# A change to a kernel

A Trainium2 kernel in raw Bass. Each change is traced through the code before it is run; then its result is given, and at the end why.

## The inputs

From the reference program:

~~~python
kernel_name = 'mk_xattn_seq_d1_seqx_r4_661fa9'
~~~

The reference program's inputs, by name, type and shape:

~~~text
x: float32 [32, 256, 256]
ctx_768: float32 [32, 256, 192]
L0_xattn_Wq1: float32 [256, 1024]
L0_xattn_Wk1: float32 [256, 1024]
L0_xattn_Wv1: float32 [256, 1024]
L0_xattn_Wo1: float32 [1024, 256]
L0_xattn_bo1: float32 [256]
L0_xattn_Wq2: float32 [256, 1024]
L0_xattn_Wk2: float32 [192, 1024]
L0_xattn_Wv2: float32 [192, 1024]
L0_xattn_Wo2: float32 [1024, 256]
L0_xattn_bo2: float32 [256]
L0_xattn_Wp: float32 [256, 2048]
L0_xattn_bp: float32 [2048]
L0_xattn_W2: float32 [1024, 256]
L0_xattn_b2: float32 [256]
L0_xattn_g1: float32 [256]
L0_xattn_be1: float32 [256]
L0_xattn_g2: float32 [256]
L0_xattn_be2: float32 [256]
L0_xattn_g3: float32 [256]
L0_xattn_be3: float32 [256]
~~~

## The kernel

This version passes the check below. Parts that the changes do not touch are left out, as marked.

~~~python
from contextlib import ExitStack
import concourse.bass as bass
from concourse import mybir
F32 = mybir.dt.float32
F32R = mybir.dt.float32r
ALU = mybir.AluOpType
ACT = mybir.ActivationFunctionType
AX_X = mybir.AxisListType.X
P = 128
DIM = 256
KT = DIM // P
SEQ = 256
TT = SEQ // P
HEADS = 16
DHEAD = 64
INNER = HEADS * DHEAD
PAIRS = HEADS // 2
CTX = 192
FF = 4 * DIM
EPS = 1e-5
SCALE = DHEAD ** -0.5
HEAD_ROWS = (slice(0, DHEAD), slice(DHEAD, P))
RING = 4
SCORES, EXPS, NORMED, TURNED, LOADED, WEIGHTED, PROJECTED = 1, 2, 3, 4, 6, 6, 8
QUAD = 32
QUADS = P // QUAD
TURN = 2 * TT * TT * QUAD
TURN_CONTEXT, TURN_H = 2, 4
V_COLS = INNER // 4
FIRST, LOOP, LAST, DRAIN, SEAM = range(5)
SELF, CROSS = range(2)
def counts(c):
    return not isinstance(c, int) or c > 0
def sequences(nc, eng, n, step):
    def sequence(b, part, stage):
        for p in range(0, PAIRS, 2):
            step(b, p, part, stage)
# ... lines 38 to 41 left out
    sequence(n - 1, LAST, SELF)
    sequence(n, SEAM, CROSS)
    with nc.Fori(n + 1, 2 * n - 1, engines=[eng.engine], hint_back_edge=True) as b:
        sequence(b, LOOP, CROSS)
    sequence(2 * n - 1, LAST, CROSS)
    for p in range(0, PROJECTED, 2):
        step(2 * n, p, DRAIN, CROSS)
def ahead(part, stage):
    return part in (FIRST, LOOP, SEAM) or part == LAST and stage == SELF
def stage_ahead(part, stage):
    return CROSS if part == LAST else stage
def stage_behind(part, stage):
    return SELF if part == SEAM else stage
def split_turn(b, part, stage):
    if isinstance(b, int) and b == 1:
        return 0
    if part == LAST and stage == SELF:
        return 1
    return 2 if part == SEAM else None
def alive(part, p, lag):
    return p >= lag if part == FIRST else p < lag if part == DRAIN else True
def make_identity(nc, pool, ident, made):
    pool.memset(ident[:], 0.0).then_inc(made, 1)
    pool.wait_ge(made, 1)
    pool.affine_select(out=ident[:], in_=ident[:], compare_op=ALU.not_equal, fill=1.0, base=0,
                       pattern=[[-1, P]], channel_multiplier=1).then_inc(made, 1)
WEIGHTS = ("wq", "wk", "wv", "wo")
W_COLS = KT * INNER
CROSS_HIGH = {(0, 0): ("wq", 0), (0, 2): ("wk", 0), (0, 4): ("wk", 1), (0, 6): ("wv", 0),
              (1, 0): ("wq", 1), (1, 2): ("wv", 1), (1, 4): ("wo", 0), (2, 0): ("wo", 1)}
CROSS_LOW_DVE = {(0, 4): ("wq", 0), (1, 4): ("wq", 1)}
CROSS_LOW_POOL = {(0, 4): ("wk", 0), (0, 6): ("wk", 1), (1, 0): ("wv", 0), (1, 4): ("wv", 1),
                  (2, 0): ("wo", 0), (2, 4): ("wo", 1)}
LOW_PARTS = (1, 2)
class AttentionWeights:
    def __init__(self, buffer, loaded, hi_ready, lo_ready, sources):
        self.w_hi, self.w_lo, self.w_raw = buffer
        self.loaded, self.hi_ready, self.lo_ready = loaded, hi_ready, lo_ready
        self.sources = dict(zip(WEIGHTS, sources))
    def columns(self, w):
        i = WEIGHTS.index(w)
        return slice(i * W_COLS, (i + 1) * W_COLS)
    def hi(self, w):
        return self.w_hi[:, self.columns(w)]
    def lo(self, w):
        return self.w_lo[:, self.columns(w)]
    def raw(self, w):
        return self.w_raw[:, self.columns(w)]
    def count(self, w):
        return 48 if self.sources[w].shape[0] == CTX else 16
    def load(self, sp):
        for w, src in self.sources.items():
            dst = self.raw(w)
            if src.shape[0] == CTX:
                sp.dma_start(dst[:, 0:INNER], src[0:P, :]).then_inc(self.loaded[w], 16)
                sp.dma_start(dst[0:CTX - P, INNER:], src[P:CTX, :]).then_inc(self.loaded[w], 16)
                sp.dma_start(dst[CTX - P:P, INNER:], src[P:CTX, :]).then_inc(self.loaded[w], 16)
            else:
                sp.dma_start(dst.rearrange("p (k n) -> p k n", n=src.shape[1]),
                             src.rearrange("(k p) n -> p k n", p=P)).then_inc(self.loaded[w], 16)
    def split_high(self, act, w):
        act.wait_ge(self.loaded[w], self.count(w))
        act.activation(self.hi(w), self.raw(w), ACT.Copy,
                       scale=SCALE if w == "wq" else 1.0).then_inc(self.hi_ready[w], 1)
    def half(self, w, i):
        start = WEIGHTS.index(w) * W_COLS + i * (W_COLS // 2)
        return slice(start, start + W_COLS // 2)
    def split_high_half(self, act, w, i):
        act.wait_ge(self.loaded[w], self.count(w))
        c = self.half(w, i)
        act.activation(self.w_hi[:, c], self.w_raw[:, c], ACT.Copy,
                       scale=SCALE if w == "wq" else 1.0).then_inc(self.hi_ready[w], 1)
    def split_low_half(self, eng, w, i):
        eng.wait_ge(self.hi_ready[w], i + 1)
        c = self.half(w, i)
        if w == "wq":
            eng.scalar_tensor_tensor(self.w_lo[:, c], self.w_raw[:, c], SCALE, self.w_hi[:, c].bitcast(F32),
                                     ALU.mult, ALU.subtract).then_inc(self.lo_ready[w], 1)
        else:
            eng.tensor_tensor(self.w_lo[:, c], self.w_raw[:, c], self.w_hi[:, c].bitcast(F32),
                              ALU.subtract).then_inc(self.lo_ready[w], 1)
    def split_low(self, eng, w):
        eng.wait_ge(self.hi_ready[w], 1)
        if w == "wq":
            eng.scalar_tensor_tensor(self.lo(w), self.raw(w), SCALE, self.hi(w).bitcast(F32),
                                     ALU.mult, ALU.subtract).then_inc(self.lo_ready[w], 1)
        else:
            eng.tensor_tensor(self.lo(w), self.raw(w), self.hi(w).bitcast(F32),
                              ALU.subtract).then_inc(self.lo_ready[w], 1)
WP_PARTS = 4
class FeedForwardWeights:
    def __init__(self, buffer, loaded, hi_ready, lo_ready, wp, w2):
        self.loaded, self.hi_ready, self.lo_ready, self.wp, self.w2 = loaded, hi_ready, lo_ready, wp, w2
        self.hi, self.lo, self.raw = (b[:, 0:3 * W_COLS] for b in buffer)
        self.hi_free, _, self.raw_free = (b[:, 3 * W_COLS:4 * W_COLS] for b in buffer)
        self.wp_hi, self.wp_lo, self.raw_wp = (b[:, 0:2 * W_COLS] for b in buffer)
        self.w2_hi, self.w2_lo, self.raw_w2 = (b[:, 2 * W_COLS:3 * W_COLS] for b in buffer)
    def load(self, sp, i):
        if i < KT:
            sp.dma_start(self.raw_wp.rearrange("p (k n) -> p k n", k=KT)[:, i],
                         self.wp[i * P:(i + 1) * P, :]).then_inc(self.loaded["wp"], 16)
        else:
            sp.dma_start(self.raw_w2.rearrange("p (k n) -> p k n", n=DIM),
                         self.w2.rearrange("(k p) n -> p k n", p=P)).then_inc(self.loaded["w2"], 16)
    def part(self, i):
        n = 2 * W_COLS // WP_PARTS
        return slice(i * n, (i + 1) * n) if i < WP_PARTS else slice(2 * W_COLS, 3 * W_COLS)
    def split_high(self, act, i):
        if i < WP_PARTS:
            act.wait_ge(self.loaded["wp"], 16 * KT)
        else:
            act.wait_ge(self.loaded["w2"], 16)
        c = self.part(i)
        act.activation(self.hi[:, c], self.raw[:, c], ACT.Copy).then_inc(self.hi_ready, 1)
    def split_low(self, eng, i):
        eng.wait_ge(self.hi_ready, i + 1)
        c = self.part(i)
        eng.tensor_tensor(self.lo[:, c], self.raw[:, c], self.hi[:, c].bitcast(F32),
                          ALU.subtract).then_inc(self.lo_ready, 1)
GROUP = 2
GT = GROUP * TT
GTOK = GROUP * SEQ
HT = FF // P
DOWN = 2
FF_TURN = GT * KT * QUAD
class FeedForward:
    def __init__(self, nc, es, weights, x_in, bp, b2, gamma, beta):
        def sem(name):
            return es.enter_context(nc.semaphore("ff_" + name))
        def kept(name, shape, dt):
            return es.enter_context(nc.sbuf_tensor("ff_" + name, shape, dt))
# ... lines 173 to 184 left out
        with ExitStack() as overlay:
            def sb(name, shape, dt):
                return overlay.enter_context(nc.sbuf_tensor("ff_" + name, shape, dt))
# ... lines 188 to 202 left out
        self.turns = nc.dram_tensor("ff_turns", [QUADS, QUAD, QUADS, FF_TURN], F32).ap()
# ... lines 204 to 215 left out
        self.h_hi_ready = sem("h_hi_ready")
        self.h_ready = sem("h_ready")
    def load_consts(self, nc, sp):
        bp, b2, gamma, beta = self.sources
        with nc.allow_non_contiguous_dma(reason="columns of 128 scales"):
            sp.dma_start(self.gamma_c[:], gamma.rearrange("(k p) -> p k", p=P)).then_inc(self.consts_loaded, 16)
            sp.dma_start(self.beta_c[:], beta.rearrange("(k p) -> p k", p=P)).then_inc(self.consts_loaded, 16)
            sp.dma_start(self.bp_c[:], bp.rearrange("(k p) -> p k", p=P)).then_inc(self.consts_loaded, 16)
        sp.dma_start(self.b2_row[:], b2.partition_broadcast(P)).then_inc(self.consts_loaded, 16)
    def load_first(self, sp):
        sp.dma_start(self.xt[:, 0], self.x[0].rearrange("(t p) d -> p t d", p=P)).then_inc(self.x_loaded[0], 16)
    def norm_stats(self, nc, dve, b, parity):
        dve.wait_ge(self.x_loaded[parity], 8 * (b - parity) + 16)
        for t in range(GT):
            nc.vector.bn_stats(self.stats[:, t], self.xt[:, parity, t]).then_inc(self.stats_ready, 1)
        dve.wait_ge(self.stats_ready, GT * (b + 1))
        nc.vector.memset(self.pause[:], 0.0)
        for t in range(GT):
            nc.vector.bn_aggr(self.meanvar[:, t], self.stats[:, t]).then_inc(self.meanvar_ready, 1)
        dve.wait_ge(self.meanvar_ready, GT * (b + 1))
        nc.vector.tensor_scalar(self.var_eps[:], self.meanvar[:, :, 1], EPS, None, ALU.add).then_inc(self.var_ready, 1)
    def norm_power(self, pool, b):
        pool.wait_ge(self.var_ready, b + 1)
        if counts(c := b):
            pool.wait_ge(self.xnorm_ready, c)
        pool.tensor_tensor(self.rstd[:], self.var_eps[:], self.minus_half[:], ALU.pow).then_inc(self.rstd_ready, 1)
    def norm_apply(self, nc, dve, b, parity):
        dve.wait_ge(self.rstd_ready, b + 1)
        if counts(b):
            dve.wait_ge(self.h_transposed, 1)
        for t in range(GT):
            last = nc.vector.tensor_scalar(self.xnorm[:, t], self.xt[:, parity, t], self.meanvar[:, t, 0:1],
                                           self.rstd[:, t:t + 1], ALU.subtract, ALU.mult)
        last.then_inc(self.xnorm_ready, 1)
    def turn(self, nc, dve, b):
        dve.wait_ge(self.xnorm_ready, b + 1)
        if counts(c := 16 * QUADS * (b - 1)):
            dve.wait_ge(self.turn_stored, c)
        nc.vector.transpose(self.blocks[:].rearrange("p (j a q) -> p a j q", j=QUADS, q=QUAD),
                            self.xnorm[:].rearrange("p t (k j q) -> p (t k) j q", j=QUADS, q=QUAD)
                            ).then_inc(self.turned, 1)
    def transpose_first(self, nc, pe, banks):
        pe.wait_ge(self.xnorm_ready, 1)
        for k in range(KT):
            for t in range(GT):
                last = nc.tensor.transpose(banks[k][:, t * P:(t + 1) * P], self.xnorm[:, t, k * P:(k + 1) * P],
                                           self.ident[:])
        last.then_inc(self.h_transposed, 1)
    def scale_first(self, act, banks):
        act.wait_ge(self.consts_loaded, 64)
        act.wait_ge(self.h_transposed, 1)
        for k in range(KT):
            last = act.activation(self.h_t[:, k], banks[k][:], ACT.Identity, bias=self.beta_c[:, k:k + 1],
                                  scale=self.gamma_c[:, k:k + 1])
        last.then_inc(self.h_t_ready, 1)
        act.wait_ge(self.h_t_ready, 1)
        act.activation(self.h_hi[:, 0], self.h_t[:], ACT.Copy).then_inc(self.h_hi_ready, 1)
    def low_first(self, nc, dve):
        dve.wait_ge(self.h_hi_ready, 1)
        nc.vector.tensor_tensor(self.h_lo[:, 0], self.h_t[:], self.h_hi[:, 0].bitcast(F32),
                                ALU.subtract).then_inc(self.h_ready, 1)
def attention(nc, tag, x_in, ctx_in, x_out, weights, bo, gamma, beta, ff, y_stored):
    n = x_in[SELF].shape[0]
    with ExitStack() as es:
        def sb(name, shape, dt):
            return es.enter_context(nc.sbuf_tensor(tag + name, shape, dt))
        def bank(name, banks=1):
            return es.enter_context(nc.psum_tensor(tag + name, [P, banks * 512], F32))
        def sem(name):
            return es.enter_context(nc.semaphore(tag + name))
# ... lines 286 to 290 left out
        ct = sb("ct", [P, TT, DIM], F32)
        c_t = sb("c_t", [P, KT, SEQ], F32)
        c_hi = sb("c_hi", [P, KT, SEQ], F32R)
        c_lo = sb("c_lo", [P, SEQ], F32R)
        ident, ff_w = ff.ident, ff.weights
# ... lines 296 to 317 left out
        turns = nc.dram_tensor(tag + "turns", [PAIRS, QUADS, QUAD, QUADS, TURN], F32).ap()
# ... lines 319 to 345 left out
        h_hi_ready = sem("h_hi_ready")
        h_ready = sem("h_ready")
        c_transposed = sem("c_transposed")
        c_t_ready = sem("c_t_ready")
        c_hi_ready = sem("c_hi_ready")
        c_packed_ready = sem("c_packed_ready")
        c_lo_ready = sem("c_lo_ready")
        qk_done = sem("qk_done")
        qk_hi_ready = sem("qk_hi_ready")
        qk_ready = sem("qk_ready")
        v_done = sem("v_done")
        v_ready = sem("v_ready")
        scores_done = sem("scores_done")
        neg_max_ready = sem("neg_max_ready")
        exps_done = sem("exps_done")
        inv_ready = sem("inv_ready")
        probs_ready = sem("probs_ready")
        turned = sem("turned")
        turn_stored = [sem("turn_stored0"), sem("turn_stored1")]
        turn_loaded = [sem(f"turn_loaded{i}") for i in range(RING)]
        pv_done = sem("pv_done")
        o_hi_ready = sem("o_hi_ready")
        o_ready = sem("o_ready")
        wo_done = sem("wo_done")
        y_added = sem("y_added")
        def rows(seq):
            return seq.rearrange("(t p) d -> p t d", p=P)
        def stored_count(b, q):
            return 16 * QUADS * (PAIRS // 2 * b + q // 2 + 1)
        block = es.enter_context(nc.Block())
        @block.sync
        def _(sp):
            def load_context(local):
                c = rows(ctx_in[local])
                sp.dma_start(ct[:, :, 0:CTX], c).then_inc(ctx_loaded, 16)
                sp.dma_start(ct[:, :, CTX:DIM], c[:, :, P:CTX]).then_inc(ctx_loaded, 16)
            def load_next(b, stage):
                local = b - n * stage
                sp.wait_ge(xnorm_ready, b)
                sp.dma_start(xt[:], rows(x_in[stage][local])).then_inc(x_loaded, 16)
                if stage == CROSS:
                    if counts(local):
                        sp.wait_ge(c_transposed, local)
                    load_context(local)
            def load_residual(b, stage):
                sp.dma_start(xres[:], rows(x_in[stage][b - n * stage])).then_inc(residual_loaded, 16)
            def store(b, stage):
                sp.wait_ge(y_added, b + 1)
                sp.dma_start(rows(x_out[stage][b - n * stage]), yout[:]).then_inc(y_stored, 16)
            def store_turn(b, p):
                s = PAIRS * b + p - TURNED
                slot = (p - TURNED) % PAIRS
                sp.wait_ge(turned, s + 1)
                for i in range(QUADS):
                    sp.dma_start(turns[slot, :, :, i].rearrange("j k n -> k j n"),
                                 blocks[QUAD * i:QUAD * (i + 1), slot % 2].rearrange("k (j n) -> k j n", j=QUADS)
                                 ).then_inc(turn_stored[slot % 2], 16)
            def load_turn(b, p):
                slot = (p - LOADED) % PAIRS
                sp.wait_ge(turn_stored[slot % 2], stored_count(b, p - LOADED))
                sp.dma_start(probs_t[:, slot % RING], turns[slot].rearrange("j k i n -> (j k) (i n)")
                             ).then_inc(turn_loaded[slot % RING], 16)
            def step(b, p, part, stage):
                for pair in (p, p + 1):
                    if alive(part, pair, LOADED):
                        load_turn(b, pair)
                if ahead(part, stage) and p == 0:
                    load_next(b + 1, stage_ahead(part, stage))
                for pair in (p, p + 1):
                    if alive(part, pair, TURNED):
                        store_turn(b, pair)
                if part == FIRST and p == 2:
                    weights[CROSS].load(sp)
                if part == SEAM and p >= 2:
                    sp.wait_ge(v_done, PAIRS // 2 * n)
                    sp.wait_ge(qk_done, PAIRS * n)
                    ff_w.load(sp, p // 2 - 1)
                if part in (LOOP, LAST, SEAM) and p == 6:
                    store(b - 1, stage_behind(part, stage))
                if part == SEAM and p == 0:
                    ff.load_consts(nc, sp)
                if part == DRAIN and p == 0:
                    ff.load_first(sp)
                if part != FIRST and p == 2:
                    if counts(c := 16 * (b - 1)):
                        sp.wait_ge(y_stored, c)
                    load_residual(b - 1, stage_behind(part, stage))
            sp.dma_start(xt[:], rows(x_in[SELF][0])).then_inc(x_loaded, 16)
            weights[SELF].load(sp)
            sequences(nc, sp, n, step)
            store(2 * n - 1, CROSS)
        @block.gpsimd
        def _(pool):
            make_identity(nc, pool, ident, ident_made)
            pool.memset(minus_half[:], -0.5).then_inc(half_made, 1)
            pool.memset(eps[:], EPS).then_inc(half_made, 1)
            pool.memset(ff.minus_half[:], -0.5).then_inc(half_made, 1)
            pool.wait_ge(half_made, 3)
            def norm_power(b):
                pool.wait_ge(meanvar_ready, TT * (b + 1))
                if counts(c := b):
                    pool.wait_ge(xnorm_ready, c)
                pool.tensor_tensor(var_eps[:], meanvar[:, :, 1], eps[:], ALU.add).then_inc(var_ready, 1)
                pool.wait_ge(var_ready, b + 1)
                pool.tensor_tensor(rstd[:], var_eps[:], minus_half[:], ALU.pow).then_inc(rstd_ready, 1)
            def norm_apply(b):
                pool.wait_ge(rstd_ready, b + 1)
                if counts(c := b):
                    pool.wait_ge(h_transposed, c)
                mean = meanvar[:, :, 0:1].to_broadcast([P, TT, DIM])
                pool.tensor_tensor(xnorm[:], xt[:], mean, ALU.subtract).then_inc(centred, 1)
                pool.wait_ge(centred, b + 1)
                pool.tensor_tensor(xnorm[:], xnorm[:], rstd[:].unsqueeze(2).to_broadcast([P, TT, DIM]),
                                   ALU.mult).then_inc(xnorm_ready, 1)
            def low_h(b):
                pool.wait_ge(h_hi_ready, b + 1)
                pool.tensor_tensor(h_lo[:], h_t[:], h_hi[:].bitcast(F32), ALU.subtract).then_inc(h_ready, 1)
            def low_context(local):
                pool.wait_ge(c_hi_ready, local + 1)
                pool.tensor_tensor(c_lo[:], c_t[:, 0], c_hi[:, 0].bitcast(F32), ALU.subtract).then_inc(c_lo_ready, 1)
            def residual(b, stage):
                pool.wait_ge(residual_loaded, 16 * (b + 1))
                bias = bo_row[:, stage].unsqueeze(1).to_broadcast([P, TT, DIM])
                pool.tensor_tensor(xres[:], xres[:], bias, ALU.add).then_inc(xres_ready, 1)
            def normalise(b, p):
                s = PAIRS * b + p - NORMED
                slot = (p - NORMED) % RING
                pool.wait_ge(inv_ready, s + 1)
                scale = row_inv[:, slot].unsqueeze(2).to_broadcast([P, 2 * TT, SEQ])
                tile = probs[:, slot % 2].rearrange("p h t k -> p (h t) k")
                pool.tensor_tensor(tile, tile, scale, ALU.mult).then_inc(probs_ready, 1)
            def step(b, p, part, stage):
                for pair in (p, p + 1):
                    if alive(part, pair, NORMED):
                        normalise(b, pair)
                if part != FIRST and p == 4:
                    residual(b - 1, stage_behind(part, stage))
                if ahead(part, stage) and p == 2:
                    norm_power(b + 1)
                    norm_apply(b + 1)
                if (split_turn(b, part, stage), p) in CROSS_LOW_POOL:
                    weights[CROSS].split_low_half(pool, *CROSS_LOW_POOL[split_turn(b, part, stage), p])
                if ahead(part, stage) and p == 6:
                    low_h(b + 1)
                    if stage_ahead(part, stage) == CROSS:
                        low_context(b + 1 - n)
                if part == DRAIN and p == 2:
                    ff.norm_power(pool, 0)
                if part == DRAIN and p in (2, 4):
                    for i in (p - 1, p):
                        ff_w.split_low(pool, i)
            norm_power(0)
            norm_apply(0)
            low_h(0)
            pool.wait_ge(h_ready, 1)
            weights[SELF].split_low(pool, "wo")
            pool.wait_ge(biases_loaded, 32)
            sequences(nc, pool, n, step)
        @block.scalar
        def _(act):
            with nc.allow_non_contiguous_dma(reason="columns of 128 scales"):
                for stage in (SELF, CROSS):
                    act.dma_start(gamma_c[:, stage], gamma[stage].rearrange("(k p) -> p k", p=P)
                                  ).then_inc(scales_loaded, 16)
                    act.dma_start(beta_c[:, stage], beta[stage].rearrange("(k p) -> p k", p=P)
                                  ).then_inc(scales_loaded, 16)
            for stage in (SELF, CROSS):
                act.dma_start(bo_row[:, stage], bo[stage].partition_broadcast(P)).then_inc(biases_loaded, 16)
            def exps(s, slot, h):
                act.wait_ge(neg_max_ready, s + 1)
                if counts(c := s - 1):
                    act.wait_ge(turned, c)
                for t in range(TT):
                    i = TT * h + t
                    last = act.activation(probs[:, slot % 2, h, t], scores[:, slot % 2, h, t], ACT.Exp,
                                          bias=neg_max[:, slot % 2, i:i + 1],
                                          accum_out=row_sum[:, slot, i:i + 1])
                last.then_inc(exps_done, 1)
            def scale_shift(b, stage):
                act.wait_ge(h_transposed, b + 1)
                if counts(c := b):
                    act.wait_ge(h_ready, c)
                for k in range(KT):
                    last = act.activation(h_t[:, k], ps_misc[:, k * SEQ:(k + 1) * SEQ], ACT.Identity,
                                          bias=beta_c[:, stage, k:k + 1],
                                          scale=gamma_c[:, stage, k:k + 1])
                last.then_inc(h_t_ready, 1)
            def high_h(b):
                act.wait_ge(h_t_ready, b + 1)
                if counts(c := PAIRS * b):
                    act.wait_ge(qk_done, c)
                if counts(c := PAIRS // 2 * b):
                    act.wait_ge(v_done, c)
                act.activation(h_hi[:], h_t[:], ACT.Copy).then_inc(h_hi_ready, 1)
            def high_context(b):
                act.wait_ge(c_t_ready, b - n + 1)
                if counts(c := PAIRS * b):
                    act.wait_ge(qk_done, c)
                if counts(c := PAIRS // 2 * b):
                    act.wait_ge(v_done, c)
                act.activation(c_hi[:], c_t[:], ACT.Copy).then_inc(c_hi_ready, 1)
            def copy_v(b, p):
                quarter = p // 2
                act.wait_ge(v_done, PAIRS // 2 * b + quarter + 1)
                if counts(c := PAIRS * (b - 1) + p + 2):
                    act.wait_ge(pv_done, c)
                act.activation(v[:, :, quarter * V_COLS:(quarter + 1) * V_COLS],
                               ps_misc[:].rearrange("p (t n) -> p t n", n=V_COLS), ACT.Copy).then_inc(v_ready, 1)
            def high_o(b, p):
                act.wait_ge(pv_done, PAIRS * b + p - PROJECTED + 2)
                act.activation(o_hi[:].rearrange("p s q -> p (s q)"), ps_o[:], ACT.Copy).then_inc(o_hi_ready, 1)
            def high_parts(g, p):
                act.wait_ge(qk_done, g + 1)
                if counts(c := g - 1):
                    act.wait_ge(scores_done, c)
                act.activation(qk_hi[:, p % 2], ps_qk[:], ACT.Copy).then_inc(qk_hi_ready, 1)
            def step(b, p, part, stage):
                g = PAIRS * b + p
                if alive(part, p, PROJECTED):
                    high_o(b, p)
                if part != DRAIN:
                    high_parts(g, p)
                    copy_v(b, p)
                if alive(part, p, EXPS):
                    for h in range(2):
                        exps(g - EXPS, (p - EXPS) % RING, h)
                if part != DRAIN:
                    if ahead(part, stage) and p == TURN_H:
                        scale_shift(b + 1, stage_ahead(part, stage))
                    if ahead(part, stage) and p == 6:
                        high_h(b + 1)
                        if stage_ahead(part, stage) == CROSS:
                            high_context(b + 1)
                    high_parts(g + 1, p + 1)
                if alive(part, p + 1, EXPS):
                    for h in range(2):
                        exps(g + 1 - EXPS, (p + 1 - EXPS) % RING, h)
                if (split_turn(b, part, stage), p) in CROSS_HIGH:
                    weights[CROSS].split_high_half(act, *CROSS_HIGH[split_turn(b, part, stage), p])
                if part == DRAIN and p < 6:
                    for i in ((0,), (1, 2), (3, 4))[p // 2]:
                        ff_w.split_high(act, i)
                if part == DRAIN and p == 4:
                    ff.scale_first(act, (ps_qk, ps_misc))
            weights[SELF].split_high(act, "wq")
            weights[SELF].split_high(act, "wk")
            act.wait_ge(scales_loaded, 64)
            scale_shift(0, SELF)
            high_h(0)
            weights[SELF].split_high(act, "wv")
            weights[SELF].split_high(act, "wo")
            sequences(nc, act, n, step)
        @block.vector
        def _(dve):
            def norm_stats(b):
                dve.wait_ge(x_loaded, 16 * (b + 1))
                for t in range(TT):
                    nc.vector.bn_stats(stats[:, t], xt[:, t]).then_inc(stats_ready, 1)
                dve.wait_ge(stats_ready, TT * (b + 1))
                nc.vector.memset(pause[:], 0.0)
                for t in range(TT):
                    nc.vector.bn_aggr(meanvar[:, t], stats[:, t]).then_inc(meanvar_ready, 1)
            def context_copy(local):
                dve.wait_ge(c_transposed, local + 1)
                nc.vector.tensor_copy(c_t[:].rearrange("p k q -> p (k q)"), ps_misc[:]).then_inc(c_t_ready, 1)
            def output(b):
                dve.wait_ge(wo_done, PAIRS * (b + 1))
                dve.wait_ge(xres_ready, b + 1)
                nc.vector.tensor_tensor(yout[:].rearrange("p t d -> p (t d)"), ps_y[:],
                                        xres[:].rearrange("p t d -> p (t d)"), ALU.add).then_inc(y_added, 1)
            def low_context(local):
                dve.wait_ge(c_hi_ready, local + 1)
                nc.vector.tensor_tensor(c_hi[64:P, 1], c_t[64:P, 1], c_hi[64:P, 1].bitcast(F32),
                                        ALU.subtract).then_inc(c_packed_ready, 1)
            def maxima(s, slot):
                dve.wait_ge(scores_done, s + 1)
                nc.vector.tensor_reduce(neg_max[:, slot].rearrange("p (h t) -> p h t", h=2), scores[:, slot], AX_X,
                                        ALU.max, negate=True).then_inc(neg_max_ready, 1)
            def low_parts(g, p):
                slot = p % 2
                dve.wait_ge(qk_hi_ready, g + 1)
                if counts(c := g - 1):
                    dve.wait_ge(scores_done, c)
                nc.vector.tensor_tensor(qk_lo[:, slot], ps_qk[:], qk_hi[:, slot].bitcast(F32),
                                        ALU.subtract).then_inc(qk_ready, 1)
            def turn(b, p):
                s = PAIRS * b + p - TURNED
                slot = (p - TURNED) % 2
                dve.wait_ge(probs_ready, s + 1)
                if counts(c := stored_count(b, p - TURNED - 2)):
                    dve.wait_ge(turn_stored[slot], c)
                nc.vector.transpose(blocks[:, slot].rearrange("p (j a q) -> p a j q", j=QUADS, q=QUAD),
                                    probs[:, slot].rearrange("p h t (k j q) -> p (h t k) j q", j=QUADS, q=QUAD)
                                    ).then_inc(turned, 1)
            def inverse(b, p):
                s = PAIRS * b + p - NORMED
                slot = (p - NORMED) % RING
                dve.wait_ge(exps_done, 2 * s + 2)
                nc.vector.reciprocal(row_inv[:, slot], row_sum[:, slot]).then_inc(inv_ready, 1)
            def low_o(b, p):
                dve.wait_ge(o_hi_ready, PAIRS // 2 * b + (p - PROJECTED) // 2 + 1)
                nc.vector.tensor_tensor(o_lo[:].rearrange("p s q -> p (s q)"), ps_o[:],
                                        o_hi[:].rearrange("p s q -> p (s q)").bitcast(F32),
                                        ALU.subtract).then_inc(o_ready, 1)
            def step(b, p, part, stage):
                g = PAIRS * b + p
                if alive(part, p, NORMED):
                    inverse(b, p)
                if alive(part, p, PROJECTED):
                    low_o(b, p)
                if alive(part, p, TURNED):
                    turn(b, p)
                if part != DRAIN:
                    low_parts(g, p)
                if part != FIRST and p == 6:
                    output(b - 1)
                if alive(part, p + 1, TURNED):
                    turn(b, p + 1)
                if alive(part, p + 1, NORMED):
                    inverse(b, p + 1)
                if ahead(part, stage) and p == 2:
                    norm_stats(b + 1)
                if alive(part, p, SCORES):
                    maxima(g - SCORES, (p - SCORES) % 2)
                if part != DRAIN:
                    low_parts(g + 1, p + 1)
                if ahead(part, stage) and p == TURN_CONTEXT and stage_ahead(part, stage) == CROSS:
                    context_copy(b + 1 - n)
                if ahead(part, stage) and p == 6 and stage_ahead(part, stage) == CROSS:
                    low_context(b + 1 - n)
                if alive(part, p + 1, SCORES):
                    maxima(g + 1 - SCORES, (p + 1 - SCORES) % 2)
                if (split_turn(b, part, stage), p) in CROSS_LOW_DVE:
                    weights[CROSS].split_low_half(nc.vector, *CROSS_LOW_DVE[split_turn(b, part, stage), p])
                if part == DRAIN and p == 0:
                    ff_w.split_low(nc.vector, 0)
                    ff.norm_stats(nc, dve, 0, 0)
                if part == DRAIN and p == 2:
                    ff.norm_apply(nc, dve, 0, 0)
                if part == DRAIN and p == 4:
                    ff.low_first(nc, dve)
            norm_stats(0)
            for w in ("wq", "wk", "wv"):
                weights[SELF].split_low(nc.vector, w)
            sequences(nc, dve, n, step)
        @block.tensor
        def _(pe):
            def terms(stage, source_h, w):
                hi, lo = by_k[stage][w]
                if source_h:
                    for k in range(KT):
                        yield h_hi[:, k], hi[:, k]
                        yield h_hi[:, k], lo[:, k]
                    for k in range(KT):
                        yield h_lo[:, k], hi[:, k]
                else:
                    yield c_hi[:, 0], hi[:, 0]
                    yield c_hi[:, 0], lo[:, 0]
                    yield c_hi[:, 1], hi[:, 1]
                    yield c_hi[:, 1], lo[:, 1]
                    yield c_lo[:], hi[:, 0]
            def project_pair(out, p, stage, source_h, w, h_count=None, c_count=None):
                passes = list(terms(stage, source_h, w))
                for i, (a, m) in enumerate(passes):
                    if h_count is not None and i == 2 * KT:
                        pe.wait_ge(h_ready, h_count)
                    if c_count is not None and i == len(passes) - 1:
                        pe.wait_ge(c_lo_ready, c_count)
                    last = nc.tensor.matmul(out, m[:, p * P:(p + 1) * P], a, start=i == 0, stop=i == len(passes) - 1)
                return last
            def project_v(b, p, part, stage):
                quarter = p // 2
                if counts(c := PAIRS // 2 * b + quarter):
                    pe.wait_ge(v_ready, c)
                if ahead(part, stage) and p == TURN_CONTEXT + 2 and stage_ahead(part, stage) == CROSS:
                    pe.wait_ge(c_t_ready, b + 2 - n)
                if ahead(part, stage) and p == TURN_H + 2:
                    pe.wait_ge(h_t_ready, b + 2)
                if part in (FIRST, SEAM) and p == 0:
                    pe.wait_ge(weights[stage].lo_ready["wv"], LOW_PARTS[stage])
                passes = list(terms(stage, stage == SELF, "wv"))
                for t in range(TT):
                    for j, (a, m) in enumerate(passes):
                        last = nc.tensor.matmul(ps_misc[:, t * V_COLS:(t + 1) * V_COLS], a[:, t * P:(t + 1) * P],
                                                m[:, quarter * V_COLS:(quarter + 1) * V_COLS],
                                                start=j == 0, stop=j == len(passes) - 1)
                last.then_inc(v_done, 1)
            def transposes(src, done):
                for k in range(KT):
                    for t in range(TT):
                        last = nc.tensor.transpose(ps_misc[:, k * SEQ + t * P:k * SEQ + (t + 1) * P],
                                                   src[:, t, k * P:(k + 1) * P], ident[:])
                last.then_inc(done, 1)
            def transpose_h(b, stage):
                pe.wait_ge(xnorm_ready, b + 1)
                if counts(c := PAIRS // 2 * b - 1):
                    pe.wait_ge(v_ready, c)
                if stage == CROSS:
                    pe.wait_ge(c_t_ready, b - n + 1)
                transposes(xnorm, h_transposed)
            def transpose_context(b):
                pe.wait_ge(ctx_loaded, 32 * (b - n + 1))
                pe.wait_ge(v_ready, PAIRS // 2 * b - 2)
                transposes(ct, c_transposed)
            def project_qk(b, p, part, stage):
                pe.wait_ge(h_hi_ready, b + 1)
                if counts(c := PAIRS * b + p):
                    pe.wait_ge(qk_ready, c)
                if part in (FIRST, SEAM) and p == 0:
                    pe.wait_ge(weights[stage].lo_ready["wq"], LOW_PARTS[stage])
                project_pair(ps_qk[:, 0:SEQ], p, stage, True, "wq", b + 1 if p == 0 else None)
                if part in (FIRST, SEAM) and p == 0:
                    pe.wait_ge(weights[stage].lo_ready["wk"], LOW_PARTS[stage])
                first = stage == CROSS and p == 0
                if first:
                    pe.wait_ge(c_packed_ready, b - n + 1)
                project_pair(ps_qk[:, SEQ:2 * SEQ], p, stage, stage == SELF, "wk",
                             c_count=b - n + 1 if first else None).then_inc(qk_done, 1)
            def score(b, p):
                s = PAIRS * b + p - SCORES
                slot = (p - SCORES) % 2
                pe.wait_ge(qk_ready, s + 1)
                if counts(c := 2 * (s - 1)):
                    pe.wait_ge(exps_done, c)
                passes = ((qk_hi, qk_hi), (qk_lo, qk_hi), (qk_hi, qk_lo))
                for i, (q, k) in enumerate(passes):
                    for t in range(TT):
                        for h in range(2):
                            rows = HEAD_ROWS[h]
                            last = nc.tensor.matmul(scores[:, slot, h, t], q[rows, slot, t * P:(t + 1) * P],
                                                    k[rows, slot, SEQ:2 * SEQ], start=i == 0 and t == 0,
                                                    stop=i == len(passes) - 1 and t == TT - 1,
                                                    skip_group_check=True)
                last.then_inc(scores_done, 1)
            def weigh(b, p):
                q = (p - WEIGHTED) % PAIRS
                seq = b if p >= WEIGHTED else b - 1
                pe.wait_ge(v_ready, PAIRS // 2 * seq + q // 2 + 1)
                if counts(c := PAIRS // 2 * b + (p - WEIGHTED) // 2):
                    pe.wait_ge(o_ready, c)
                slot = (p - WEIGHTED) % RING
                pe.wait_ge(turn_loaded[slot], 16 * (PAIRS // RING * b + (p - WEIGHTED) // RING + 1))
                turned_t = probs_t[:, slot].rearrange("p (i h t k q) -> p h k t i q", h=2, t=TT, k=TT, q=QUAD)
                half = q % 2
                for k in range(TT):
# ... lines 791 to 810 left out
            def step(b, p, part, stage):
                if part != DRAIN:
                    project_qk(b, p, part, stage)
                    project_v(b, p, part, stage)
                for pair in (p, p + 1):
                    if alive(part, pair, PROJECTED):
                        project_out(b, pair, stage_behind(part, stage))
                if part != DRAIN:
                    project_qk(b, p + 1, part, stage)
                if ahead(part, stage) and p == TURN_CONTEXT and stage_ahead(part, stage) == CROSS:
                    transpose_context(b + 1)
                if ahead(part, stage) and p == TURN_H:
                    transpose_h(b + 1, stage_ahead(part, stage))
                if part == DRAIN and p == 4:
                    ff.transpose_first(nc, pe, (ps_qk, ps_misc))
                for pair in (p, p + 1):
                    if alive(part, pair, SCORES):
                        score(b, pair)
                for pair in (p, p + 1):
                    if alive(part, pair, WEIGHTED):
                        weigh(b, pair)
            pe.wait_ge(ident_made, 2)
            transpose_h(0, SELF)
            sequences(nc, pe, n, step)
def feed_forward(nc, tag, f, x_out, before, before_count):
    n = f.x.shape[0]
    x_in, weights = f.x, f.weights
    with ExitStack() as es:
        def bank(name, banks=1):
            return es.enter_context(nc.psum_tensor(tag + name, [P, banks * 512], F32))
        def sem(name):
            return es.enter_context(nc.semaphore(tag + name))
# ... lines 843 to 855 left out
        x_loaded, xnorm_ready, h_transposed = f.x_loaded, f.xnorm_ready, f.h_transposed
        h_t_ready, h_hi_ready, h_ready = f.h_t_ready, f.h_hi_ready, f.h_ready
        gate_done = sem("gate_done")
        a_done = sem("a_done")
# ... lines 860 to 866 left out
        def rows(group):
            return group.rearrange("(t p) d -> p t d", p=P)
        def groups(eng, step):
            for j in range(HT):
                step(0, 0, j, FIRST)
            with nc.Fori(1, n - 1, 2, engines=[eng.engine], hint_back_edge=True) as b:
                for j in range(HT):
                    step(b, 1, j, LOOP)
                for j in range(HT):
                    step(b + 1, 0, j, LOOP)
            for j in range(HT):
                step(n - 1, 1, j, LAST)
            for j in range(DOWN):
                step(n, 0, j, DRAIN)
# ... lines 881 to 883 left out
            def load(b, parity):
                if counts(c := b - 1):
                    sp.wait_ge(xnorm_ready, c)
                    sp.wait_ge(xres_ready, c)
                sp.dma_start(xt[:, parity], rows(x_in[b])).then_inc(x_loaded[parity], 16)
            def store(b):
                sp.wait_ge(y_added, 2 * (b + 1))
                sp.dma_start(rows(x_out[b]), yout[:]).then_inc(y_stored, 16)
            def turn_back(b):
                sp.wait_ge(f.turned, b)
                for i in range(QUADS):
                    sp.dma_start(f.turns[:, :, i].rearrange("j k n -> k j n"),
                                 f.blocks[QUAD * i:QUAD * (i + 1)].rearrange("k (j n) -> k j n", j=QUADS)
                                 ).then_inc(f.turn_stored, 16)
                sp.wait_ge(f.turn_stored, 16 * QUADS * b)
                sp.dma_start(f.x_back[:], f.turns.rearrange("j k i n -> (j k) (i n)")).then_inc(f.back_loaded, 16)
# ... lines 900 to 920 left out
            def residual(b, parity):
                pool.wait_ge(x_loaded[parity], 8 * (b - parity) + 16)
                if counts(c := 2 * b):
                    pool.wait_ge(y_added, c)
                if counts(c := 16 * b):
                    pool.wait_ge(y_stored, c)
                bias = b2_row[:].unsqueeze(1).to_broadcast([P, GT, DIM])
                pool.tensor_tensor(xres[:], xt[:, parity], bias, ALU.add).then_inc(xres_ready, 1)
# ... lines 929 to 937 left out
        def _(act):
            act.wait_ge(f.consts_loaded, 64)
            def step(b, parity, j, part):
                if part == DRAIN:
                    return
                i = HT * b + j
                slot = j % 2
                act.wait_ge(gate_done, i + 1)
                if counts(c := i - 1):
                    act.wait_ge(gated_ready, c)
                act.activation(gelu[:, slot], ps_gate[slot][:], ACT.Gelu,
                               bias=bp_c[:, HT + j:HT + j + 1]).then_inc(gelu_ready, 1)
                act.wait_ge(gated_ready, i + 1)
                if counts(c := i - 1):
                    act.wait_ge(down_done, c)
                act.activation(u_hi[:, slot], gated[:, slot], ACT.Copy).then_inc(u_hi_ready, 1)
            groups(act, step)
        @block.vector
        def _(dve):
            def scale_shift(b):
                dve.wait_ge(f.back_loaded, 16 * b)
                back = f.x_back[:].rearrange("p (i t k q) -> p k t i q", i=QUADS, t=GT, k=KT)
                for k in range(KT):
                    last = nc.vector.tensor_scalar(h_t[:, k].rearrange("p (t i q) -> p t i q", t=GT, i=QUADS),
                                                   back[:, k], gamma_c[:, k:k + 1],
                                                   beta_c[:, k:k + 1], ALU.mult, ALU.add)
                last.then_inc(h_t_ready, 1)
            def split_h(b, parity):
                dve.wait_ge(h_t_ready, b + 1)
                if counts(c := HT * (b - 1)):
                    dve.wait_ge(a_done, c)
                nc.vector.tensor_copy(h_hi[:, parity], h_t[:]).then_inc(h_hi_ready, 1)
                dve.wait_ge(h_hi_ready, b + 1)
                nc.vector.tensor_tensor(h_lo[:, parity], h_t[:], h_hi[:, parity].bitcast(F32),
                                        ALU.subtract).then_inc(h_ready, 1)
            dve.wait_ge(f.consts_loaded, 64)
            def step(b, parity, j, part):
                i = HT * b + j
                slot = j % 2
                if part != DRAIN:
                    dve.wait_ge(a_done, i + 1)
                    dve.wait_ge(gelu_ready, i + 1)
                    if counts(c := i - 1):
                        dve.wait_ge(u_ready, c)
                    nc.vector.scalar_tensor_tensor(gated[:, slot], ps_a[slot][:], bp_c[:, j:j + 1], gelu[:, slot],
                                                   ALU.add, ALU.mult).then_inc(gated_ready, 1)
                if j == DOWN - 1 and part != FIRST:
                    dve.wait_ge(down_done, HT * b)
                    dve.wait_ge(xres_ready, b)
                    for half in range(2):
                        r = slice(half * TT, (half + 1) * TT)
                        nc.vector.tensor_tensor(yout[:, r].rearrange("p t d -> p (t d)"),
                                                ps_y[:, half * 512:(half + 1) * 512],
                                                xres[:, r].rearrange("p t d -> p (t d)"),
                                                ALU.add).then_inc(y_added, 1)
                if part != DRAIN:
                    dve.wait_ge(u_hi_ready, i + 1)
                    if counts(c := i - 1):
                        dve.wait_ge(down_done, c)
                    nc.vector.tensor_tensor(u_lo[:, slot], gated[:, slot], u_hi[:, slot].bitcast(F32),
                                            ALU.subtract).then_inc(u_ready, 1)
                if part in (FIRST, LOOP):
                    if j == 1:
                        f.norm_stats(nc, dve, b + 1, 1 - parity)
                    if j == 2:
                        f.norm_apply(nc, dve, b + 1, 1 - parity)
                        f.turn(nc, dve, b + 1)
                    if j == 6:
                        scale_shift(b + 1)
                        split_h(b + 1, 1 - parity)
            groups(dve, step)
        @block.tensor
        def _(pe):
            def up(out, column, parity, done):
                passes = [t for k in range(KT) for t in ((wp_hi, h_hi, k), (wp_hi, h_lo, k), (wp_lo, h_hi, k))]
                for i, (w, h, k) in enumerate(passes):
                    last = nc.tensor.matmul(out, w[:, k, column:column + P], h[:, parity, k], start=i == 0, stop=i == 5)
                last.then_inc(done, 1)
            def step(b, parity, j, part):
                i = HT * b + j
                slot = j % 2
                if part != DRAIN:
                    pe.wait_ge(h_ready, b + 1)
                    if part == FIRST and j == 0:
                        pe.wait_ge(weights.lo_ready, WP_PARTS + 1)
                    if counts(c := i - 1):
                        pe.wait_ge(gelu_ready, c)
                    up(ps_gate[slot][:], FF + j * P, parity, gate_done)
                    if counts(c := i - 1):
                        pe.wait_ge(gated_ready, c)
                    up(ps_a[slot][:], j * P, parity, a_done)
                if alive(part, j, DOWN):
                    q = (j - DOWN) % HT
                    pe.wait_ge(u_ready, i - DOWN + 1)
                    if q == 0:
                        if counts(c := 2 * b):
                            pe.wait_ge(y_added, c)
                    for t in range(GT):
                        for s, (a, m) in enumerate(((u_hi, w2_hi), (u_lo, w2_hi), (u_hi, w2_lo))):
                            last = nc.tensor.matmul(ps_y[:, t * DIM:(t + 1) * DIM], a[:, q % 2, t * P:(t + 1) * P],
                                                    m[:, q], start=q == 0 and t % 2 == 0 and s == 0,
                                                    stop=q == HT - 1 and t % 2 == 1 and s == 2,
                                                    skip_group_check=True)
                    last.then_inc(down_done, 1)
            groups(pe, step)
_W = "L0_xattn_"
_INS = ["x", "ctx_768"] + [_W + w for w in (
    "Wq1", "Wk1", "Wv1", "Wo1", "bo1", "Wq2", "Wk2", "Wv2", "Wo2", "bo2", "Wp", "bp", "W2", "b2",
    "g1", "be1", "g2", "be2", "g3", "be3")]
def block_program(nc, a, out):
    x1 = nc.dram_tensor("after_self_attention", a["x"].shape, F32).ap()
    x2 = nc.dram_tensor("after_cross_attention", a["x"].shape, F32).ap()
    w = {k[len(_W):]: v for k, v in a.items() if k.startswith(_W)}
    with ExitStack() as es:
        w_split = []
        for i in range(2):
            with nc.sbuf_tensor(f"w_raw{i}", [P, len(WEIGHTS) * W_COLS], F32) as w_raw:
                pass
            w_lo = es.enter_context(nc.sbuf_tensor(f"w_lo{i}", [P, len(WEIGHTS) * W_COLS], F32R))
            w_hi = es.enter_context(nc.sbuf_tensor(f"w_hi{i}", [P, len(WEIGHTS) * W_COLS], F32R))
            w_split.append((w_hi, w_lo, w_raw))
        def sems(tag, names):
            return {k: es.enter_context(nc.semaphore(f"{tag}_{k}")) for k in names}
        def attention_weights(tag, buffer, names):
            return AttentionWeights(buffer, sems(tag + "loaded", WEIGHTS), sems(tag + "hi_ready", WEIGHTS),
                                    sems(tag + "lo_ready", WEIGHTS), [w[k] for k in names])
# ... lines 1064 to 1068 left out
        y_stored = es.enter_context(nc.semaphore("y_stored"))
# ... lines 1070 to 1073 left out
def kernel(**inputs):
# ... lines 1075 to 1079 left out
    for name in _INS:
        arrays["in_" + name] = np.ascontiguousarray(inputs[name])
        aps[name] = nc.dram_tensor("in_" + name, arrays["in_" + name].shape, F32, kind="ExternalInput").ap()
    out = nc.dram_tensor("out", arrays["in_x"].shape, F32, kind="ExternalOutput").ap()
# ... lines 1084 to 1087 left out
~~~

## The check

Each version is built for the chip and then run in the instruction-level simulator with its race detector on. The run must end, and the outputs must be finite and agree with the reference within bounds. A version can fail by a data race, a semaphore race, a deadlock, NaN or inf, wrong values, a read of memory that it has not written, or a refusal by the build. The simulator fills memory that was never written with NaN and refuses most reads of bytes that still belong to an earlier tile. The race detector takes semaphore waits and drains, with what follows from them, as order. Queue order serves between TensorE's matmuls and transposes, except in the row-tile case below; on another engine it does not order a compute instruction's write after an earlier compute instruction's read, whatever the distance. It also counts as data races, when nothing orders them, two engines on one PSUM bank and 32-partition quadrant, reads included; two matmuls from different row tiles of one tiling mode into one bank and quadrant; and two Pool instructions in which different Q7 cores both read or both write the same 16 partitions, the cores being counted from each operand's start partition. A wait on an engine's compute instruction covers its earlier compute instructions. Most reads of SBUF or PSUM bytes last written under another tensor's name are refused, padding included.

## Change 1, to the kernel above

~~~diff
--- before.py
+++ after.py
@@ -462,6 +462,10 @@
                 pool.tensor_tensor(h_lo[:], h_t[:], h_hi[:].bitcast(F32), ALU.subtract).then_inc(h_ready, 1)
             def low_context(local):
                 pool.wait_ge(c_hi_ready, local + 1)
+                pool.wait_ge(h_ready, local + n + 1)
+                pool.tensor_tensor(c_hi[64:P, 1], c_t[64:P, 1], c_hi[64:P, 1].bitcast(F32),
+                                   ALU.subtract).then_inc(c_packed_ready, 1)
+                pool.wait_ge(c_packed_ready, local + 1)
                 pool.tensor_tensor(c_lo[:], c_t[:, 0], c_hi[:, 0].bitcast(F32), ALU.subtract).then_inc(c_lo_ready, 1)
             def residual(b, stage):
                 pool.wait_ge(residual_loaded, 16 * (b + 1))
@@ -475,9 +479,14 @@
                 tile = probs[:, slot % 2].rearrange("p h t k -> p (h t) k")
                 pool.tensor_tensor(tile, tile, scale, ALU.mult).then_inc(probs_ready, 1)
             def step(b, p, part, stage):
-                for pair in (p, p + 1):
-                    if alive(part, pair, NORMED):
-                        normalise(b, pair)
+                if alive(part, p, NORMED):
+                    normalise(b, p)
+                if ahead(part, stage) and p == 6:
+                    low_h(b + 1)
+                    if stage_ahead(part, stage) == CROSS:
+                        low_context(b + 1 - n)
+                if alive(part, p + 1, NORMED):
+                    normalise(b, p + 1)
                 if part != FIRST and p == 4:
                     residual(b - 1, stage_behind(part, stage))
                 if ahead(part, stage) and p == 2:
@@ -485,10 +494,6 @@
                     norm_apply(b + 1)
                 if (split_turn(b, part, stage), p) in CROSS_LOW_POOL:
                     weights[CROSS].split_low_half(pool, *CROSS_LOW_POOL[split_turn(b, part, stage), p])
-                if ahead(part, stage) and p == 6:
-                    low_h(b + 1)
-                    if stage_ahead(part, stage) == CROSS:
-                        low_context(b + 1 - n)
                 if part == DRAIN and p == 2:
                     ff.norm_power(pool, 0)
                 if part == DRAIN and p in (2, 4):
@@ -613,10 +618,6 @@
                 dve.wait_ge(xres_ready, b + 1)
                 nc.vector.tensor_tensor(yout[:].rearrange("p t d -> p (t d)"), ps_y[:],
                                         xres[:].rearrange("p t d -> p (t d)"), ALU.add).then_inc(y_added, 1)
-            def low_context(local):
-                dve.wait_ge(c_hi_ready, local + 1)
-                nc.vector.tensor_tensor(c_hi[64:P, 1], c_t[64:P, 1], c_hi[64:P, 1].bitcast(F32),
-                                        ALU.subtract).then_inc(c_packed_ready, 1)
             def maxima(s, slot):
                 dve.wait_ge(scores_done, s + 1)
                 nc.vector.tensor_reduce(neg_max[:, slot].rearrange("p (h t) -> p h t", h=2), scores[:, slot], AX_X,
@@ -671,8 +672,6 @@
                     low_parts(g + 1, p + 1)
                 if ahead(part, stage) and p == TURN_CONTEXT and stage_ahead(part, stage) == CROSS:
                     context_copy(b + 1 - n)
-                if ahead(part, stage) and p == 6 and stage_ahead(part, stage) == CROSS:
-                    low_context(b + 1 - n)
                 if alive(part, p + 1, SCORES):
                     maxima(g + 1 - SCORES, (p + 1 - SCORES) % 2)
                 if (split_turn(b, part, stage), p) in CROSS_LOW_DVE:
~~~

### Trace

1. Hunks in order.
 - Pool `low_context`: adds a wait on `h_ready`, a subtract on `c_hi[64:P, 1]` and `c_t[64:P, 1]`, a `c_packed_ready` increment and a wait on that increment.
 - Pool `step`, top: the pair loop is opened out. At p == 6, `low_h(b + 1)` and `low_context(b + 1 - n)` sit between `normalise(b, 6)` and `normalise(b, 7)`.
 - Pool `step`, lower: the old placement is removed.
 - DVE `low_context`: removed, with its `c_hi_ready` wait.
 - DVE `step`: its call is removed.

2. Operands of the new subtract. All are SBUF tensors from `sb("c_t", ...)` and `sb("c_hi", ..., F32R)`, 64 partitions from 64, columns 256 to 511. The Trainium skill's GPSIMD page bars that engine only from PSUM, and no PSUM operand occurs. Both inputs and the output start at 64. `c_lo` is already an F32R output of a Pool subtract with a bitcast input, and `normalise` is in place, so the form is not new. No tensor is added.

3. Who writes those bytes? `context_copy` fills all of `c_t` and increments `c_t_ready`; `high_context` waits for it, writes all of `c_hi` and increments `c_hi_ready`. Pool waits `pool.wait_ge(c_hi_ready, local + 1)`. Rows 64 to 127 of k = 1 are thus written under the same names before the read.

4. Counts. `low_h(b)` leaves `h_ready` at b+1. At the end of the self stage b = n-1 and local = 0: `low_h(n)` gives n+1, and the new wait asks 0+n+1. In the cross loop at b = n+1, local = 2: `low_h(n+2)` gives n+3, asked n+3. At the last call, b = 2n-2, local = n-1: 2n given, 2n asked. `c_packed_ready` reaches 1, 3 and n, matching `local + 1`. The last cross sequence has `ahead` false, so neither side runs. Each semaphore has one incrementing engine.

5. Do different Q7 cores meet on the same partitions? Counted from start partition 64, the subtract gives partitions 64 to 79 to core 0, while a full-height instruction gives them to core 4. Immediately before stands `low_h`, full height; `pool.wait_ge(h_ready, local + n + 1)` awaits it, and this wait covers the earlier `normalise(b, 6)` and any earlier weight split. Immediately after stands the `c_lo` subtract; `pool.wait_ge(c_packed_ready, local + 1)` separates them. `normalise(b, 7)` follows later still. The GPSIMD page says consecutive Pool instructions are no barrier between cores, and the check counts two cores both reading or both writing the same 16 partitions as a race; both borders therefore need a wait or an explicit drain, and both have the wait.

6. Could the earlier `low_h` close a cycle? Take sequence b at p = 6, g = 8b+6. `low_h(b+1)` waits `h_hi_ready` at b+2. ACT's `high_h(b+1)` waits `qk_done` at 8(b+1), so `project_qk(b, 7)` must finish, and that waits `qk_ready` at 8b+7, from DVE `low_parts(8b+6)`. Before it on DVE stand `inverse(b, 6)`, `low_o(b, 6)` and `turn(b, 6)`. That turn has s = 8b+2 and waits `probs_ready` 8b+3, given by `normalise(b, 5)`. None needs the delayed `normalise(b, 7)`, which gives 8b+5.

7. ACT before `high_h` in that step: `high_o(b, 6)`, `high_parts`, `copy_v` and `exps(8b+4)`. The exponentials wait `turned` 8b+3, which is `turn(b, 6)`, and `neg_max_ready` 8b+5, from the maxima in step 4. `high_o` waits `pv_done` 8b, made by PE at the end of the previous step. Again `probs_ready` 8b+5 is not asked.

8. PE before `project_qk(b, 7)`: `project_v(b, 6)` waits `v_ready` 4b+3 and `h_t_ready` b+2, the latter from `scale_shift(b+1)` at p = 4; that in turn waits `h_ready` b+1 from the previous `low_h`. `project_out` is left out, and its waits cannot be read; its printed companion `low_o(b, 6)` comes on DVE before the turns.

9. Of the remaining DVE instructions of the step, `turn(b, 7)` asks `probs_ready` 8b+4, which is `normalise(b, 6)`, kept in front of `low_h`. `inverse(b, 7)` asks exponentials of s = 8b+4, already before `high_h` on ACT. The first request for 8b+5 is `turn(b+1, 0)`, and Pool reaches `normalise(b, 7)` once ACT has passed `high_h` and `high_context`. In FIRST, b = 0, the same numbers hold: `normalise(0, 6)` is s = 3 and its `inverse` needs eight `exps_done`, reached in ACT step 4. The chain stays acyclic.

10. `high_context` on ACT waits `c_t_ready`, given by `context_copy` at p = 2, and the PE counts above. ACT waits for nothing from Pool's `low_context` there, so Pool's `c_hi_ready` wait is met.

11. The removed DVE wait. What did it order? The next `context_copy` overwrites `c_t`, formerly after DVE's own read. Now Pool reads those rows. `context_copy` waits `c_transposed`; PE's `transpose_context` follows `project_qk` at p = 0, which waited `c_packed_ready` and `c_lo_ready` of the same sequence. Both Pool reads, and through Pool's `c_hi_ready` wait the ACT read, precede the overwrite.

12. `c_hi` written again by the next `high_context`: it waits `qk_done` and `v_done` of the sequence that read it, and PE waited `c_packed_ready` before reading. PE's first reads of k = 1 come behind `pe.wait_ge(c_packed_ready, b - n + 1)`; `project_v` follows in the queue. `h_lo` written earlier by `low_h` is guarded by the `qk_done` wait in `high_h`.

13. Other DVE work after the removed call: `maxima` waits `scores_done`, whose `score` waited `exps_done`, so `neg_max` is protected. `split_low_half` waits `hi_ready`. Neither leaned on `c_hi_ready`.

14. Values: the same subtraction over the same rows, once per context. `c_lo` reads k = 0 only, so it does not see the packed rows.

15. Weighing. No fault was found on the printed lines. The riskiest access is the half-height Pool subtract starting at partition 64 between two full-height Pool instructions; the waits on `h_ready` and `c_packed_ready` close it. The forecast is that the version passes, with a small remainder for the lines left out.

Verdict before the run: it passes the check (chance of passing: 88 in 100).

### Result

The version passed the check. It also gave the right result on a Trainium2 chip.

## Why change 1 passed

A near version failed with a data race:

~~~text
RaceCondition: Serialization hazard (Pool instruction with Q7 core 4 reading SBUF partitions 64-79 then Pool instruction with Q7 core 0 reading SBUF partitions 64-79): the earlier instruction is Pool instruction #463 and engine Pool is only synchronized with Pool instructions through #459 when the current instruction issues; two Q7 cores both reading, or both writing, the same 16 SBUF partitions at the same time can corrupt data and hang the Pool engine (seen on trn2 hardware). Make the Pool engine wait for the earlier instruction's completion before it issues the current one.
Earlier instruction:
[cut]
~~~

From that version to this one:

~~~diff
--- before.py
+++ after.py
@@ -463,6 +463,8 @@
             def low_context(local):
                 pool.wait_ge(c_hi_ready, local + 1)
+                pool.wait_ge(h_ready, local + n + 1)
                 pool.tensor_tensor(c_hi[64:P, 1], c_t[64:P, 1], c_hi[64:P, 1].bitcast(F32),
                                    ALU.subtract).then_inc(c_packed_ready, 1)
+                pool.wait_ge(c_packed_ready, local + 1)
                 pool.tensor_tensor(c_lo[:], c_t[:, 0], c_hi[:, 0].bitcast(F32), ALU.subtract).then_inc(c_lo_ready, 1)
             def residual(b, stage):
~~~

The place most likely to break is the half-height subtract on `c_hi[64:P, 1]`, moved to Pool. Its operands start at partition 64, so core 0 serves partitions 64-79, while in the full-height `low_h` before it and the `c_lo` subtract after it core 4 serves them. The rule comes from the message: two Q7 cores both reading, or both writing, the same 16 partitions must be separated by a wait for the earlier instruction's completion. The GPSIMD page adds that consecutive Pool instructions are no barrier between cores.

Two lines supply that order. `pool.wait_ge(h_ready, local + n + 1)` awaits `low_h`, whose increment brings `h_ready` to exactly that value: n+1 at local = 0, 2n at local = n-1. `pool.wait_ge(c_packed_ready, local + 1)` stands before the `c_lo` subtract.

The near version lacks both. Its message names core 4 reading partitions 64-79, then core 0 reading them: full height first, offset second. That is likely `low_h` followed by the new subtract, the border that the `h_ready` wait closes. The other border, offset first, is not named there; a version lacking only the `c_packed_ready` wait is not shown. This version passed the check and gave the right result on the chip.

The trace in hindsight. Step 5 decided it: it counted cores from the start partition and closed both borders with the two waits, which are the lines the near version lacks. Step 4's counts recompute: n+1, n+3 and 2n for `h_ready`; 1, 3 and n for `c_packed_ready`. Steps 6, 7 and 9 recount correctly, with `turn(b, 6)` at s = 8b+2 and `normalise(b, 7)` giving 8b+5. Step 8 rested partly on the left-out `project_out`, and said so; the pass settles that doubt about a deadlock in the check.

To carry over. When a Pool instruction whose operands start at a partition other than 0 is placed between full-height Pool instructions, check for a completion wait at both borders, counting the Q7 cores from each operand's start partition.
